# A change to a kernel

A Trainium2 kernel in Tile for eight cores. Each change is traced through the code before it is run; then its result is given, and at the end why.

## The inputs

From the reference program:

~~~python
kernel_name = 'mk_sandwich_d1_jaxref_r2_cc0a2e'
_drawn_inputs = setup_float32
def setup_float32(seed: int=0):
    np.random.seed(seed)
    _w = jnp.asarray
    def _L0_attn_setup():
        import jax, jax.numpy as jnp
        import numpy as np
        B, S, D = (8, 1024, 512)
        key = jax.random.key(0)
        x = jax.random.normal(key, (B, S, D), dtype=jnp.float32)
        return {'x': x}
    _L0_attn_in = _L0_attn_setup()
    def _L0_ffn_setup():
        import jax, jax.numpy as jnp
        import numpy as np
        NUM_EXPERTS = 8
        TOP_K = 2
        D_MODEL = 512
        EXPERT_CAP = 256
        B, S = (4, 1024)
        key = jax.random.key(0)
        ks = jax.random.split(key, 4)
        scale = 1.0 / np.sqrt(D_MODEL)
        x = jax.random.normal(ks[0], (B, S, D_MODEL), dtype=jnp.float32)
        gate_w = jax.random.normal(ks[1], (D_MODEL, NUM_EXPERTS), dtype=jnp.float32) * scale
        w1 = jax.random.normal(ks[2], (NUM_EXPERTS, D_MODEL, EXPERT_CAP), dtype=jnp.float32) * scale
        b1 = jnp.zeros((NUM_EXPERTS, EXPERT_CAP), dtype=jnp.float32)
        w2 = jax.random.normal(ks[3], (NUM_EXPERTS, EXPERT_CAP, D_MODEL), dtype=jnp.float32) * (1.0 / np.sqrt(EXPERT_CAP))
        b2 = jnp.zeros((NUM_EXPERTS, D_MODEL), dtype=jnp.float32)
        return {'x': x, 'gate_w': gate_w, 'w1': w1, 'b1': b1, 'w2': w2, 'b2': b2}
    _L0_ffn_in = _L0_ffn_setup()
    _d = {'L0_attn_x': _L0_attn_in['x'], 'L0_ffn_gate_w': _L0_ffn_in['gate_w'], 'L0_ffn_w1': _L0_ffn_in['w1'], 'L0_ffn_b1': _L0_ffn_in['b1'], 'L0_ffn_w2': _L0_ffn_in['w2'], 'L0_ffn_b2': _L0_ffn_in['b2']}
    _x0 = _d['L0_attn_x']
    _d['L0_attn_x'] = jax.random.normal(jax.random.fold_in(jax.random.key(0), 1), (8, 1024, 512), dtype=_x0.dtype)
    del _x0
    return _d
def setup_float32(seed=0):
    import zlib
    import numpy as np
    out = dict(_drawn_inputs(seed))
    spreads = {'L0_ffn_b1': (0.0, 0.1), 'L0_ffn_b2': (0.0, 0.1)}
    factors = {}
    for name, (base, spread) in spreads.items():
        noise = np.random.default_rng([zlib.crc32(name.encode()), seed]).standard_normal(out[name].shape)
        drawn = base * np.exp(spread * noise) if base else spread * noise
        out[name] = jnp.asarray(drawn.astype(out[name].dtype))
    for name, factor in factors.items():
        out[name] = (out[name] * factor).astype(out[name].dtype)
    return out
def setup_inputs():
    return {k: jnp.asarray(v).astype(jnp.bfloat16) for k, v in setup_float32(0).items()}
~~~

## The kernel

This version passes the check below.

~~~python
import contextlib
import concourse.bass as bass
from concourse import mybir
from concourse.libnrt import (
    PhysicalAddress,
    get_dma_mask_from_physical,
    logical_to_physical_core_id,
)
from concourse.masks import make_identity
ACT = mybir.ActivationFunctionType
ALU = mybir.AluOpType
AX = mybir.AxisListType
ET = mybir.EngineType
BF = mybir.dt.bfloat16
F32 = mybir.dt.float32
I32 = mybir.dt.int32
U32 = mybir.dt.uint32
EPS = 1e-5
NE = 8
D = 512
NT = 8
LIMIT = 128
def input_shard_spec():
    return {"L0_attn_x": (("core_a", "core_b", "hbm"), None, None)}
def kernel(tc, ins, outs):
    nc = tc.nc
    x, gw = ins["L0_attn_x"], ins["L0_ffn_gate_w"]
    w1, b1, w2, b2 = ins["L0_ffn_w1"], ins["L0_ffn_b1"], ins["L0_ffn_w2"], ins["L0_ffn_b2"]
    out = outs[0]
    V, A, G, T, S = nc.vector, nc.scalar, nc.gpsimd, nc.tensor, nc.sync
    groups = [[0, 1], [2, 3, 4], [5, 6, 7]]
    onchip = (0, 2)
    group_of = {i: n for n, g in enumerate(groups) for i in g}
    with (
        tc.tile_pool(name="const", bufs=1) as cp,
        tc.tile_pool(name="big", bufs=1) as bp,
        tc.tile_pool(name="work", bufs=3) as wp,
        tc.tile_pool(name="small", bufs=4) as sp,
        tc.tile_pool(name="dram", bufs=1, space=bass.MemoryType.DRAM) as dp,
        tc.psum_pool(name="ps1", bufs=1) as ps1,
        contextlib.ExitStack() as pools,
    ):
        recv = bp.tile([128, 7, NT, D], BF, name="recv")
        xs = bp.tile([128, NT, D], BF, name="xs")
        gws = cp.tile([128, 4, NE], BF, name="gws")
        b1s = cp.tile([128, NE, 2], BF, name="b1s")
        w1s = bp.tile([128, NE * 1024], BF, name="w1s")
        w2s = bp.tile([128, NE * 1024], BF, name="w2s")
        b2B = bp.tile([128, NE * D], BF, name="b2B")
        xg = [dp.tile([NE * 512, D], BF, name=f"xg{g}") for g in range(len(groups))]
        yg = [dp.tile([NE * 512, D], BF, name=f"yg{g}") for g in range(len(groups))]
        zt = cp.tile([128, D], BF, name="zt")
        G.memset(zt[:], 0.0)
        for t in range(NT):
            S.dma_start(out=xs[:, t, :], in_=x[0, t * 128:(t + 1) * 128, :])
        with nc.allow_non_contiguous_dma("small weights"):
            S.dma_start(out=gws[:], in_=gw.rearrange("(k p) e -> p k e", p=128))
            S.dma_start(out=b1s[:], in_=b1.rearrange("e (c p) -> p e c", p=128))
        x1 = bp.tile([128, NT, D], F32, name="x1")
        xT = x1[:, 0:4].rearrange("p a b -> p (a b)").bitcast(BF).rearrange("p (k t) -> p k t", k=4)
        for h in range(2):
            S.dma_start_transpose(out=xT[:, :, h * 512:(h + 1) * 512], in_=x[0, h * 512:(h + 1) * 512, :])
        def zero(g):
            S.dma_start(out=xg[g][0:1024, :].rearrange("(p r) d -> p r d", p=128),
                        in_=zt[:].unsqueeze(1).to_broadcast([128, 8, D]))
        for g in range(3):
            zero(g)
        for e in range(NE):
            S.dma_start(out=w1s[:, e * 1024:(e + 1) * 1024].rearrange("p (k h) -> p k h", k=4),
                        in_=w1[e].rearrange("(k p) h -> p k h", p=128))
        for e in range(NE):
            S.dma_start(out=w2s[:, e * 1024:(e + 1) * 1024].rearrange("p (c d) -> p c d", c=2),
                        in_=w2[e].rearrange("(c p) d -> p c d", p=128))
        S.dma_start(out=b2B[:], in_=b2[:, :].flatten().partition_broadcast(128))
        A.preload_act_table_set("natural_log_exp_and_others")
        eps = cp.tile([128, 1], F32, name="eps")
        G.memset(eps[:], EPS)
        ident = cp.tile([128, 128], BF, name="ident")
        make_identity(nc, ident[:])
        neg_half = cp.tile([128, 8], F32, name="neg_half")
        G.memset(neg_half[:], -0.5)
        ones_b = cp.tile([128, 128], BF, name="ones_b")
        G.memset(ones_b[:], 1.0)
        xnT = bp.tile([128, 4, 1024], BF, name="xnT")
        P = bp.tile([128, NT, 1024], BF, name="P")
        vhi = bp.tile([128, NT, D], BF, name="vhi")
        xth = xnT[:].rearrange("p k (a b) -> p (k a) b", a=2)
        ob = vhi
        mv0 = cp.tile([128, NT, 2], F32, name="mv0")
        r0 = cp.tile([128, NT], F32, name="r0")
        nb0 = cp.tile([128, NT], F32, name="nb0")
        xG = cp.tile([128, NT, NE], F32, name="xG")
        vG = cp.tile([128, NT, 2, NE], BF, name="vG")
        banks = [ps1.tile([128, 512], F32, name=f"bank{i}") for i in range(3)]
        turns = {"t": 0, "m": 0, "s": 0, "c": 0}
        def tp_turn(bank=None):
            turns["t"] += 1
            b = bank if bank is not None else turns["t"] % 2
            o = turns["t"] // 2 % 2 * 256 if bank is None else 0
            v = banks[b][:, o:o + 256]
            return v.bitcast(BF).rearrange("p (k c) -> p k c", k=4)
        def h_turn():
            turns["m"] += 1
            o = turns["m"] // 2 % 2 * 256
            return banks[turns["m"] % 2][:, o:o + 256].rearrange("p (a b) -> p a b", b=128)
        def m_turn(n, w, bank=None):
            if bank is not None:
                turns["c"] += 1
                o = 256 + turns["c"] % 8 * 32
                return banks[bank][:, o:o + n * w].rearrange("p (a b) -> p a b", b=w)
            turns["s"] += 1
            o = turns["s"] // 2 % 8 * 64
            return banks[turns["s"] % 2][:, o:o + n * w].rearrange("p (a b) -> p a b", b=w)
        upper = cp.tile([128, 128], BF, name="upper")
        G.affine_select(upper[:], ones_b[:], pattern=[[1, 128]], compare_op=ALU.is_gt, fill=0.0,
                        base=0, channel_multiplier=-1)
        iota8 = cp.tile([128, NE], F32, name="iota8")
        G.iota(iota8[:], pattern=[[1, NE]], base=0, channel_multiplier=0,
               allow_small_or_imprecise_dtypes=True)
        row = cp.tile([128, 1], F32, name="row")
        G.iota(row[:], pattern=[[1, 1]], base=-128, channel_multiplier=1, allow_small_or_imprecise_dtypes=True)
        b1f = cp.tile([128, NE * 2], F32, name="b1f")
        G.tensor_copy(b1f[:], b1s[:].rearrange("p e c -> p (e c)"))
        def stats(mv, src):
            st = sp.tile([128, 6], F32, name="st")
            V.bn_stats(st[:], src)
            V.bn_aggr(mv, st[:])
        def stats_pair(t0):
            p2 = slice(t0, t0 + 2)
            st = [sp.tile([128, 6], F32, name="st") for _ in range(2)]
            for q in range(2):
                V.bn_stats(st[q][:], xs[:, t0 + q, :])
            for q in range(2):
                V.bn_aggr(mv0[:, t0 + q, :], st[q][:])
            ve = sp.tile([128, 2], F32, name="ve")
            A.activation(ve[:], mv0[:, p2, 1], ACT.Ln, bias=eps[:])
            A.activation(r0[:, p2], ve[:], ACT.Exp, scale=-0.5)
        def norm_pair(t0):
            p2 = slice(t0, t0 + 2)
            if t0 < 4:
                V.scalar_tensor_tensor(nb0[:, p2], mv0[:, p2, 0], -1.0, r0[:, p2], ALU.mult, ALU.mult)
            xn = [wp.tile([128, D], BF, name="xn", bufs=4) for _ in range(2)]
            V.tensor_scalar(xn[0][:], xs[:, t0, :], mv0[:, t0, 0:1], r0[:, t0:t0 + 1], ALU.subtract, ALU.mult)
            if t0 < 4:
                A.activation(xn[1][:], xs[:, t0 + 1, :], ACT.Identity, bias=nb0[:, t0 + 1:t0 + 2],
                             scale=r0[:, t0 + 1:t0 + 2])
            else:
                V.tensor_scalar(xn[1][:], xs[:, t0 + 1, :], mv0[:, t0 + 1, 0:1], r0[:, t0 + 1:t0 + 2],
                                ALU.subtract, ALU.mult)
            for q in range(2):
                tp = tp_turn()
                for k in range(4):
                    T.transpose(tp[:, k, :], xn[q][:, k * 128:(k + 1) * 128], ident[:])
                A.copy(xnT[:, :, (t0 + q) * 128:(t0 + q + 1) * 128], tp)
                if t0 < 4:
                    spin(3)
        def spin(n):
            for _ in range(n):
                T.matmul(banks[2][:], lhsT=zt[:, 0:128], rhs=zt[:], start=True, stop=True)
        ps3 = pools.enter_context(tc.psum_pool(name="ps3", bufs=5))
        sc = {}
        def score(j, h):
            s = ps3.tile([128, D], F32, name="c")
            for k in range(4):
                T.matmul(s[:], lhsT=xnT[:, k, j * 128:(j + 1) * 128],
                         rhs=xnT[:, k, h * 512:(h + 1) * 512], start=(k == 0), stop=(k == 3))
            sc.setdefault(j, []).append(s)
        def gate_of_x(j):
            xgp = m_turn(1, NE)[:, 0]
            for k in range(4):
                for w in range(2):
                    T.matmul(xgp, lhsT=xT[:, k, j * 128:(j + 1) * 128], rhs=gcb[:, k, w, :],
                             start=(k == 0 and w == 0), stop=(k == 3 and w == 1))
            sc[j].append(xgp)
        def column(j):
            u = j - 2
            if u >= 0:
                sm = sc[u]
                a = sp.tile([128, 1], F32, name="a")
                vg = sp.tile([128, NE], F32, name="vg")
                V.tensor_tensor(a[:], sm[:, 0:1], sm[:, 1:2], ALU.add)
            if j < NT:
                s0, s1, xgp = sc[j]
                mh = sp.tile([128, 2], F32, name="mh")
                V.reduce_max(mh[:, 0:1], s0[:], axis=AX.X, negate=True)
            if u >= 0:
                V.reciprocal(a[:], a[:])
            if j < NT:
                V.reduce_max(mh[:, 1:2], s1[:], axis=AX.X, negate=True)
            if u >= 0:
                V.tensor_mul(a[:], a[:], r0[:, u:u + 1])
            if j < NT:
                nm = sp.tile([128, 1], F32, name="nm")
                V.tensor_tensor(nm[:], mh[:, 0:1], mh[:, 1:2], ALU.min)
            if u >= 0:
                V.tensor_scalar(vg[:], xG[:, u, :], a[:], None, ALU.mult)
            if j < NT:
                sm = sp.tile([128, 2], F32, name="sm")
                for h, sh in enumerate((s0, s1)):
                    A.activation(P[:, j, h * 512:(h + 1) * 512], sh[:], ACT.Exp, bias=nm[:], accum_out=sm[:, h:h + 1])
                A.copy(xG[:, j, :], xgp)
                sc[j] = sm
            if u >= 0:
                eng = G if u < 5 else V
                eng.tensor_scalar(vhi[:, u, :], xs[:, u, :], mv0[:, u, 0:1], a[:], ALU.subtract, ALU.mult)
                V.tensor_copy(vG[:, u, 0, :], vg[:])
                V.tensor_tensor(vG[:, u, 1, :], vg[:], vG[:, u, 0, :], ALU.subtract)
        gm = cp.tile([128, NE], F32, name="gm")
        gc = cp.tile([128, 4, NE], F32, name="gc")
        gcb = cp.tile([128, 4, 2, NE], BF, name="gcb")
        def gate_mean():
            for k in range(4):
                T.matmul(banks[2][:, 0:NE], lhsT=ones_b[:], rhs=gws[:, k, :], start=(k == 0), stop=(k == 3))
        def gate_weights():
            V.tensor_scalar(gm[:], banks[2][:, 0:NE], 1.0 / D, None, ALU.mult)
            V.tensor_tensor(gc[:], gws[:], gm[:].unsqueeze(1).to_broadcast([128, 4, NE]), ALU.subtract)
            V.tensor_copy(gcb[:, :, 0, :], gc[:])
            V.tensor_tensor(gcb[:, :, 1, :], gc[:], gcb[:, :, 0, :], ALU.subtract)
        with tc.manual_schedule(engines={ET.PE, ET.DVE, ET.Activation}):
            spin(11)
            stats_pair(0)
            stats_pair(2)
            norm_pair(0)
            stats_pair(4)
            norm_pair(2)
            stats_pair(6)
            gate_mean()
            norm_pair(4)
            score(0, 0)
            norm_pair(6)
            gate_weights()
            score(1, 0)
            score(2, 0)
            for j in range(NT):
                if j > 2:
                    score(j, 0)
                score(j, 1)
                gate_of_x(j)
                column(j)
            for j in (NT, NT + 1):
                column(j)
        nmx = cp.tile([128, NT], F32, name="nmx")
        V.tensor_scalar(nmx[:], mv0[:, :, 0], -1.0, None, ALU.mult)
        tws = cp.tile([128, NT], F32, name="tws")
        ew = cp.tile([128, NT], F32, name="ew")
        xslot = cp.tile([128, NT, 2], U32, name="xslot")
        pos = cp.tile([128, NT, 2], F32, name="pos")
        idf = cp.tile([128, NT, 2], F32, name="idf")
        past = cp.tile([128, NT, 2], F32, name="past")
        yslot = cp.tile([128, NT, 2], U32, name="yslot")
        selb = cp.tile([128, NT, NE], BF, name="selb")
        val = cp.tile([128, NT, NE], BF, name="val")
        oh = cp.tile([128, NT, 2, NE], BF, name="oh")
        mxs = cp.tile([128, NT, 8], F32, name="mxs")
        r2s = cp.tile([128, NT], F32, name="r2s")
        ctx = {}
        def context_mm(i0, j_outer=False, midway=None):
            c = [ps3.tile([128, D], F32, name="c") for _ in range(2)]
            m = m_turn(2, 2 * NE)
            def gate(q):
                sl = slice((i0 + q) * 128, (i0 + q + 1) * 128)
                for j in range(NT):
                    T.matmul(m[:, q, :], lhsT=P[:, j, sl], rhs=vG[:, j].rearrange("p a b -> p (a b)"),
                             start=(j == 0), stop=(j == NT - 1))
            def main(q, j):
                sl = slice((i0 + q) * 128, (i0 + q + 1) * 128)
                T.matmul(c[q][:], lhsT=P[:, j, sl], rhs=vhi[:, j, :], start=(j == 0), stop=(j == NT - 1))
            if j_outer:
                for j in range(NT):
                    main(0, j)
                    main(1, j)
                gate(0)
                gate(1)
            else:
                for q in range(2):
                    for j in range(NT):
                        main(q, j)
                    gate(q)
                    if q == 0 and midway:
                        midway()
            ctx[i0] = [c, m, sp.tile([128, 3], F32, name="vc")[:], sp.tile([128, 2], F32, name="rc"),
                       sp.tile([128, 2], F32, name="ss"), sp.tile([128, 2], F32, name="nbc")]
        def context_v(i0, q):
            c, m, vc, r, ss, nb = ctx[i0]
            if q == 0:
                sq = wp.tile([128, D], BF, name="sq", bufs=2)
                A.activation(sq[:], c[q][:], ACT.Square, scale=D ** -0.5, accum_out=vc[:, 0:1])
            else:
                stats(vc[:, 1:3], c[q][:])
        def rsqrt(out, v, scale, pool):
            if pool:
                G.tensor_scalar(v, v, scale, EPS, ALU.mult, ALU.add)
                G.tensor_tensor(out, v, neg_half[:, 0:2], ALU.pow)
            else:
                A.activation(v, v, ACT.Ln, bias=eps[:], scale=scale)
                A.activation(out, v, ACT.Exp, scale=-0.5)
        def warm():
            wt = sp.tile([128, 1], F32, name="wt", bufs=1)
            A.activation(wt[:], neg_half[:, 0:1], ACT.Gelu)
        def context_r(i0):
            c, m, vc, r, ss, nb = ctx[i0]
            rsqrt(r[:], vc[:, 0:3:2], 1.0, i0 == 6)
            if i0 == 6:
                mS = sp.tile([128, 2, 2 * NE], F32, name="mS", bufs=1)
                A.copy(mS[:], m)
                ctx[i0][1] = mS
        def context_x(i0):
            c, m, vc, r, ss, nb = ctx[i0]
            for q in range(2):
                i = i0 + q
                V.scalar_tensor_tensor(x1[:, i, :], c[q][:], r[:, q:q + 1], xs[:, i, :], ALU.mult, ALU.add)
                sq = wp.tile([128, D], BF, name="sq", bufs=2)
                A.activation(sq[:], x1[:, i, :], ACT.Square, bias=nmx[:, i:i + 1], accum_out=ss[:, q:q + 1])
        def context_r2(i0):
            c, m, vc, r, ss, nb = ctx[i0]
            p2 = slice(i0, i0 + 2)
            r2 = r2s[:, p2]
            rsqrt(r2, ss[:], 1.0 / D, i0 >= 4)
            eng = G if i0 >= 4 else V
            eng.tensor_tensor(nb[:], nmx[:, p2], r2, ALU.mult)
        def context_n(i0, qs=(0, 1)):
            nb = ctx[i0][5]
            for q in qs:
                A.activation(xth[:, i0 + q, :], x1[:, i0 + q, :], ACT.Identity, bias=nb[:, q:q + 1],
                             scale=r2s[:, i0 + q:i0 + q + 1])
        def context_g(i0):
            c, m, vc, r, ss, nb = ctx[i0]
            p2 = slice(i0, i0 + 2)
            lg = sp.tile([128, 2, NE], F32, name="lg")
            ix = sp.tile([128, 2, 8], U32, name="ix")
            for q in range(2):
                V.scalar_tensor_tensor(lg[:, q, :], m[:, q, 0:NE], r[:, q:q + 1], xG[:, i0 + q, :], ALU.mult, ALU.add)
            for q in range(2):
                V.scalar_tensor_tensor(lg[:, q, :], m[:, q, NE:], r[:, q:q + 1], lg[:, q, :], ALU.mult, ALU.add)
            for q in range(2):
                V.max(mxs[:, i0 + q, :], lg[:, q, :])
            for q in range(2):
                V.max_index(ix[:, q, :], mxs[:, i0 + q, :], lg[:, q, :])
            V.tensor_copy(idf[:, p2], ix[:, :, 0:2])
            G.tensor_scalar(past[:, p2], idf[:, p2], 256.0, 896.0 + 128 - LIMIT, ALU.mult, ALU.add)
            o = oh[:, p2]
            V.tensor_tensor(o.rearrange("p a b e -> p (a b) e"), iota8[:].unsqueeze(1).to_broadcast([128, 4, NE]),
                            idf[:, p2].rearrange("p a b -> p (a b)").unsqueeze(2).to_broadcast([128, 4, NE]),
                            ALU.is_equal)
            V.tensor_tensor(selb[:, p2, :], o[:, :, 0, :], o[:, :, 1, :], ALU.add)
        pres = {}
        def count_before(tiles):
            pre = m_turn(len(tiles), NE, 2)
            for q, i in enumerate(tiles):
                g = groups[group_of[i]]
                T.matmul(pre[:, q, :], lhsT=upper[:], rhs=selb[:, i, :], start=True, stop=(i == g[0]))
                for u in g[:g.index(i)]:
                    T.matmul(pre[:, q, :], lhsT=ones_b[:], rhs=selb[:, u, :], start=False, stop=(u == i - 1))
            pres[tiles[0]] = pre
        def slots(tiles):
            n, i0, pre = len(tiles), tiles[0], pres.pop(tiles[0])
            pt = slice(i0, i0 + n)
            V.scalar_tensor_tensor(val[:, pt], selb[:, pt], -128.0, pre, ALU.mult, ALU.add)
            pr = sp.tile([128, 2, 2, NE], F32, name="pr")
            for k in range(2):
                V.tensor_tensor(pr[:, 0:n, k, :], oh[:, pt, k, :], pre, ALU.mult)
            V.reduce_sum(pos[:, pt].rearrange("p a b -> p (a b)"),
                         pr[:, 0:n].rearrange("p a b e -> p (a b) e"), axis=AX.X)
            far = sp.tile([128, 2, 2], F32, name="far")
            V.scalar_tensor_tensor(far[:, 0:n], pos[:, pt], float(LIMIT), past[:, pt], ALU.is_ge, ALU.mult)
            near = sp.tile([128, 2, 2], F32, name="near")
            V.scalar_tensor_tensor(near[:, 0:n], idf[:, pt], 128.0, pos[:, pt], ALU.mult, ALU.add)
            V.tensor_add(xslot[:, pt], far[:, 0:n], near[:, 0:n])
            if any(group_of[i] not in onchip for i in tiles):
                G.tensor_scalar(yslot[:, pt], near[:, 0:n], 1023.0, None, ALU.min)
        scat = [[] for _ in groups]
        def scatter(i):
            gi = group_of[i]
            for k in range(2):
                ins_ = G.indirect_dma_start(
                    out=xg[gi][:, :], out_offset=bass.IndirectOffsetOnAxis(ap=xslot[:, i, k:k + 1], axis=0),
                    in_=xth[:, i, :], in_offset=None)
                for prev in scat[gi]:
                    tc.declare_no_dep(ins_.ins, prev.ins, reason="scatters write disjoint rows")
                scat[gi].append(ins_)
        dmx = cp.tile([128, NT, 8], F32, name="dmx")
        es = cp.tile([128, NT, 8], F32, name="es")
        def gate_probs(t0, t1):
            n = t1 - t0
            d = dmx[:, t0:t1]
            V.tensor_tensor(d, mxs[:, t0:t1], mxs[:, t0:t1, 0:1].to_broadcast([128, n, 8]), ALU.subtract)
            V.tensor_tensor(d, d, r2s[:, t0:t1].unsqueeze(2).to_broadcast([128, n, 8]), ALU.mult)
            A.activation(d, d, ACT.Tanh, scale=0.5)
            e = es[:, t0:t1]
            V.tensor_scalar(e, d, -1.0, 1.0, ALU.mult, ALU.add)
            V.reciprocal(e, e)
            V.scalar_tensor_tensor(e, d, 1.0, e, ALU.add, ALU.mult)
        def token_weights(t0, t1):
            se = sp.tile([128, NT], F32, name="se", bufs=1)
            V.reduce_sum(se[:, t0:t1], es[:, t0:t1], axis=AX.X)
            V.tensor_add(tws[:, t0:t1], es[:, t0:t1, 0], es[:, t0:t1, 1])
            V.reciprocal(tws[:, t0:t1], tws[:, t0:t1])
            V.tensor_mul(tws[:, t0:t1], tws[:, t0:t1], se[:, t0:t1])
            V.scalar_tensor_tensor(ew[:, t0:t1], tws[:, t0:t1], EPS, tws[:, t0:t1], ALU.mult, ALU.mult)
        state = {}
        xbs = {}
        yall = bp.tile([128, NE, D], BF, name="yall")
        ys = [yall, xs, yall]
        Pt = P[:].rearrange("p a b -> p (a b)")
        Q = 4
        xs0 = bp.tile([128, 2 * Q * D], BF, name="xs0")
        xst = [xs0[:], Pt[:, 0:2 * Q * D], Pt[:, 2 * Q * D:4 * Q * D]]
        def fetch(gi, h):
            xb = xst[gi][:, h * Q * D:(h + 1) * Q * D].rearrange("p (k t) -> p k t", k=4)
            S.dma_start_transpose(out=xb, in_=xg[gi][h * 512:(h + 1) * 512, :])
            for q in range(Q):
                xbs[gi, h * Q + q] = xb[:, :, q * 128:(q + 1) * 128]
        def stage_h(gi, b):
            xb = xbs.pop((gi, b))
            h = h_turn()
            for c2 in range(2):
                for k in range(4):
                    o = b * 1024 + k * 256 + c2 * 128
                    T.matmul(h[:, c2, :], lhsT=w1s[:, o:o + 128], rhs=xb[:, k, :], start=(k == 0), stop=(k == 3))
            hT = wp.tile([128, 2, 128], BF, name="hT", bufs=4)
            for c2 in range(2):
                A.activation(hT[:, c2, :], h[:, c2, :], ACT.Gelu, bias=b1f[:, b * 2 + c2:b * 2 + c2 + 1])
            state[gi, b] = hT
        def stage_y(gi, b):
            hT = state.pop((gi, b))
            y = ps3.tile([128, D], F32, name="c")
            ysb = ys[gi][:, b, :]
            for c2 in range(2):
                o = b * 1024 + c2 * 512
                T.matmul(y[:], lhsT=hT[:, c2, :], rhs=w2s[:, o:o + 512], start=(c2 == 0), stop=(c2 == 1))
            V.tensor_tensor(ysb, y[:], b2B[:, b * 512:(b + 1) * 512], ALU.add)
        def store(gi, h):
            S.dma_start(out=yg[gi][h * 512:(h + 1) * 512, :].rearrange("(q p) d -> p q d", p=128),
                        in_=ys[gi][:, h * 4:h * 4 + 4, :])
        selT = {}
        def select(i):
            bs = wp.tile([128, NE, 128], BF, name="bs", bufs=2)
            for h in range(2):
                bc = ps3.tile([128, 4, 128], F32, name="c")
                for e in range(4):
                    T.matmul(bc[:, e, :], lhsT=val[:, i, h * 4 + e:h * 4 + e + 1].to_broadcast([128, 128]),
                             rhs=ident[:], start=True, stop=True)
                A.copy(bs[:, h * 4:h * 4 + 4, :], bc[:])
            st = wp.tile([128, NE, 128], BF, name="selT")
            V.tensor_scalar(st[:], bs[:], row[:], None, ALU.is_equal)
            selT[i] = st
        def combine_pe(i, finish=True):
            st = selT.pop(i)
            f = ps3.tile([128, D], F32, name="c")
            for e in range(NE):
                T.matmul(f[:], lhsT=st[:, e, :], rhs=yall[:, e, :], start=(e == 0), stop=(e == NE - 1))
            if finish:
                finish_a(i, f[:])
            return f[:]
        over = []
        def count_all():
            cnt = m_turn(len(groups), NE, 2)
            for n, g in enumerate(groups):
                for u in g:
                    T.matmul(cnt[:, n, :], lhsT=ones_b[:], rhs=selb[:, u, :], start=(u == g[0]), stop=(u == g[-1]))
            over.append(cnt)
        def load_counts():
            cnt = over.pop()
            top = sp.tile([128, 1], F32, name="top", bufs=1)
            V.reduce_max(top[:], cnt, axis=AX.XY)
            ti = cp.tile([128, 1], I32, name="topi")
            V.tensor_copy(ti[:], top[:])
            over.append(ti)
        def load_all():
            _, vals = nc.values_load_multi_w_load_instructions(
                over[0][0:1, 0:1], engines=[ET.PE, ET.Activation, ET.DVE, ET.Pool, ET.SP], min_val=0, max_val=1024,
                skip_runtime_bounds_check_because="a count of at most 384")
            over.append(vals[0])
        def mend(*tiles):
            with tc.If(over[1] > LIMIT):
                for i in tiles:
                    dense_ffn(i)
        def dense_ffn(i):
            lo = banks[2][:, 0:256]
            hi = banks[2][:, 256:512]
            tp = lo.bitcast(BF).rearrange("p (k c) -> p k c", k=4)
            xd = xs0[:, 0:512].rearrange("p (k c) -> p k c", k=4)
            hd = xs0[:, 512:768].rearrange("p (k c) -> p k c", k=2)
            facc = xs0[:, 1024:2048].bitcast(F32)
            sf = sp.tile([128, NE], F32, name="sf", bufs=1)
            for k in range(4):
                T.transpose(tp[:, k, :], xth[:, i, k * 128:(k + 1) * 128], ident[:])
            V.tensor_copy(xd, tp)
            V.tensor_copy(sf[:], selb[:, i, :])
            V.memset(facc, 0.0)
            with tc.For_i(0, NE, 1) as e:
                h = lo.rearrange("p (a b) -> p a b", b=128)
                for c2 in range(2):
                    for k in range(4):
                        T.matmul(h[:, c2, :], lhsT=w1s[:, bass.ds(e * 1024 + (k * 256 + c2 * 128), 128)],
                                 rhs=xd[:, k, :], start=(k == 0), stop=(k == 3))
                for c2 in range(2):
                    A.activation(hd[:, c2, :], h[:, c2, :], ACT.Gelu, bias=b1f[:, bass.ds(e * 2 + c2, 1)])
                T.matmul(hi[:, 0:128], lhsT=selb[:, i, bass.ds(e, 1)].to_broadcast([128, 128]), rhs=ident[:],
                         start=True, stop=True)
                V.tensor_tensor(hd, hd, hi[:, 0:128].unsqueeze(1).to_broadcast([128, 2, 128]), ALU.mult)
                for q in range(2):
                    for c2 in range(2):
                        T.matmul(hi, lhsT=hd[:, c2, :], rhs=w2s[:, bass.ds(e * 1024 + (c2 * 512 + q * 256), 256)],
                                 start=(c2 == 0), stop=(c2 == 1))
                    V.tensor_tensor(facc[:, q * 256:(q + 1) * 256], facc[:, q * 256:(q + 1) * 256], hi, ALU.add)
                V.scalar_tensor_tensor(facc, b2B[:, bass.ds(e * D, D)], sf[:, bass.ds(e, 1)], facc, ALU.mult, ALU.add)
            finish_a(i, facc)
            finish_g(i, xs0[:, 2048:3072].bitcast(F32))
            finish_o(i)
        fin = {}
        def finish_a(i, f):
            mv = sp.tile([128, 2], F32, name="mvf")
            stats(mv[:], f)
            rr = sp.tile([128, 1], F32, name="rr")
            G.tensor_tensor(rr[:], mv[:, 1:2], ew[:, i:i + 1], ALU.add)
            G.tensor_tensor(rr[:], rr[:], neg_half[:, 0:1], ALU.pow)
            fin[i] = f, mv, rr
        def finish_g(i, g=None):
            f, mv, rr = fin[i]
            cc = sp.tile([128, 1], F32, name="cc")
            V.scalar_tensor_tensor(cc[:], mv[:, 0:1], -1.0, rr[:], ALU.mult, ALU.mult)
            if g is None:
                g = wp.tile([128, D], F32, name="g", bufs=2)[:]
            A.activation(g, f, ACT.Identity, bias=cc[:], scale=rr[:])
            fin[i] = g
        def finish_o(i):
            V.tensor_tensor(ob[:, i, :], fin.pop(i), x1[:, i, :], ALU.add)
        gathered = {}
        def gather(i):
            gi = group_of[i]
            ys = []
            for k in range(2):
                yk = wp.tile([128, D], BF, name=f"y{k}")
                G.indirect_dma_start(
                    out=yk[:], out_offset=None, in_=yg[gi][:, :],
                    in_offset=bass.IndirectOffsetOnAxis(ap=yslot[:, i, k:k + 1], axis=0))
                ys.append(yk)
            gathered[i] = ys
        def combine(i):
            ys = gathered.pop(i)
            f = wp.tile([128, D], BF, name="f", bufs=2)
            V.tensor_add(f[:], ys[0][:], ys[1][:])
            finish_a(i, f[:])
        started = []
        def root_of(arm):
            rank = arm.logical % 8
            return rank, logical_to_physical_core_id(arm.logical - rank, arm.node_id_4, trn_type="TRN2")
        def enter():
            cc = stack.enter_context(
                tc.collective(replica_groups=[list(range(8))], shared_outs=[recv[:]], sems=NT))
            started.append(cc)
        def send(tiles):
            cc = started[0]
            for arm in tc.SwitchCoreId([ET.Pool], n=128):
                rank, root = root_of(arm)
                if rank == 0 and len(started) == 1:
                    cc.wait_entry_barrier(synchronizes=[recv[:]])
                elif rank:
                    pa = PhysicalAddress.from_phys(root, node_id=arm.node_id_4)
                    for t in tiles:
                        cc.remote_dma(recv[:, rank - 1, t, :], ob[:, t, :], remote_sem=cc.sems[t],
                                      pid=pa.pnc, routing_id=pa.rid,
                                      dma_engine_mask=get_dma_mask_from_physical(arm.pa.phys, root))
            started.append(1)
        def collect(tiles):
            cc = started[0]
            for arm in tc.SwitchCoreId([ET.Pool, ET.SP], n=128):
                rank, root = root_of(arm)
                if rank == 0:
                    inc = 0
                    for r in range(1, 8):
                        ph = logical_to_physical_core_id(arm.logical + r, arm.node_id_4, trn_type="TRN2")
                        inc += bin(get_dma_mask_from_physical(ph, root)).count("1")
                    for t in tiles:
                        S.dma_start(out=out[0, t * 128:(t + 1) * 128, :], in_=ob[:, t, :])
                        cc.wait_inc(cc.sems[t], inc, acquire=[recv[:, :, t, :]])
                        S.dma_start(
                            out=out[1:8, t * 128:(t + 1) * 128, :].rearrange("r p d -> p r d"),
                            in_=recv[:, :, t, :])
        items = [(g, b) for g in range(len(groups)) for b in range(NE)]
        N = len(items)
        def do(*calls):
            return [(lambda f=f, a=a: f(*a)) for f, *a in calls]
        hooks = {0: do((context_n, 4, (1,)), (scatter, 4)),
                 1: do((context_x, 6), (context_r2, 6), (scatter, 5), (fetch, 1, 0), (fetch, 1, 1), (context_g, 6)),
                 2: do((context_n, 6, (0,))),
                 3: do((count_before, [6, 7]), (count_all,), (slots, [6, 7]), (load_counts,), (context_n, 6, (1,)),
                       (scatter, 6), (scatter, 7)),
                 4: do((select, 0)),
                 5: do((select, 1), (fetch, 2, 0), (fetch, 2, 1)),
                 7: do((gate_probs, 0, 8), (token_weights, 0, 8)),
                 10: do((load_all,),),
                 11: do((combine_pe, 0)),
                 12: do((finish_g, 0)),
                 13: do((store, 1, 0), (finish_o, 0), (mend, 0), (enter,), (send, [0])),
                 17: do((store, 1, 1), (combine_pe, 1), (collect, [0])),
                 18: do((finish_g, 1), (gather, 2), (gather, 3), (gather, 4)),
                 19: do((finish_o, 1), (mend, 1), (send, [1]), (collect, [1])),
                 20: do((select, 5)),
                 21: do((select, 6)),
                 22: do((combine, 2), (select, 7)),
                 23: do((finish_g, 2)),
                 N: do((finish_o, 2))}
        with contextlib.ExitStack() as stack:
            stack.enter_context(tc.manual_schedule(engines={ET.PE, ET.Pool, ET.SP, ET.DVE, ET.Activation}))
            context_mm(0, True)
            context_v(0, 0)
            context_v(0, 1)
            context_r(0)
            context_x(0)
            context_g(0)
            context_r2(0)
            context_mm(2)
            context_v(2, 0)
            context_n(0)
            context_v(2, 1)
            count_before([0, 1])
            slots([0, 1])
            scatter(0)
            scatter(1)
            fetch(0, 0)
            fetch(0, 1)
            context_r(2)
            context_x(2)
            context_g(2)
            context_r2(2)
            context_mm(4)
            context_v(4, 0)
            context_n(2)
            context_v(4, 1)
            count_before([2, 3])
            slots([2, 3])
            scatter(2)
            scatter(3)
            context_r(4)
            warm()
            context_x(4)
            context_g(4)
            context_mm(6)
            context_r2(4)
            context_v(6, 0)
            context_v(6, 1)
            context_r(6)
            context_n(4, (0,))
            count_before([4, 5])
            slots([4, 5])
            for n in range(N + 2):
                if n < N:
                    stage_h(*items[n])
                if n >= 2:
                    stage_y(*items[n - 2])
                for h in hooks.get(n, ()):
                    h()
            f5, f6, f7 = [combine_pe(i, False) for i in (5, 6, 7)]
            mend(2)
            send([2])
            collect([2])
            combine(3)
            finish_g(3)
            combine(4)
            finish_o(3)
            mend(3)
            send([3])
            collect([3])
            finish_g(4)
            finish_a(5, f5)
            finish_o(4)
            mend(4)
            send([4])
            collect([4])
            finish_g(5)
            finish_a(6, f6)
            finish_o(5)
            mend(5)
            send([5])
            collect([5])
            finish_g(6)
            finish_a(7, f7)
            finish_o(6)
            finish_g(7)
            finish_o(7)
            mend(6, 7)
            send([6])
            send([7])
            for i in (6, 7):
                collect([i])
~~~

## The check

Each version is built for the chip and then run in the instruction-level simulator with its race detector on. The run must end, and the outputs must be finite and agree with the reference within bounds. A version can fail by a data race, a semaphore race, a deadlock, NaN or inf, wrong values, a read of memory that it has not written, or a refusal by the build. The simulator fills memory that was never written with NaN and refuses most reads of bytes that still belong to an earlier tile. Tile gives a tile its slot at its first write; tiles of one tag take their slots in the order in which the code first writes them, while other ready work may be reordered; a deadlock over slots is found when the kernel is built. The race detector takes semaphore waits and drains, with what follows from them, as order. Queue order serves between TensorE's matmuls and transposes, except in the row-tile case below; on another engine it does not order a compute instruction's write after an earlier compute instruction's read, whatever the distance. It also counts as data races, when nothing orders them, two engines on one PSUM bank and 32-partition quadrant, reads included; two matmuls from different row tiles of one tiling mode into one bank and quadrant; and two Pool instructions in which different Q7 cores both read or both write the same 16 partitions, the cores being counted from each operand's start partition. A wait on an engine's compute instruction covers its earlier compute instructions. Most reads of SBUF or PSUM bytes last written under another tensor's name are refused, padding included.

## Change 1, to the kernel above

~~~diff
--- before.py
+++ after.py
@@ -398,6 +398,7 @@
             V.tensor_mul(tws[:, t0:t1], tws[:, t0:t1], se[:, t0:t1])
             V.scalar_tensor_tensor(ew[:, t0:t1], tws[:, t0:t1], EPS, tws[:, t0:t1], ALU.mult, ALU.mult)
         state = {}
+        gelus = []
         xbs = {}
         yall = bp.tile([128, NE, D], BF, name="yall")
         ys = [yall, xs, yall]
@@ -416,10 +417,13 @@
             for c2 in range(2):
                 for k in range(4):
                     o = b * 1024 + k * 256 + c2 * 128
-                    T.matmul(h[:, c2, :], lhsT=w1s[:, o:o + 128], rhs=xb[:, k, :], start=(k == 0), stop=(k == 3))
+                    mm = T.matmul(h[:, c2, :], lhsT=w1s[:, o:o + 128], rhs=xb[:, k, :], start=(k == 0), stop=(k == 3))
+                    for prev in gelus[-4:-2]:
+                        tc.declare_no_dep(mm.ins, prev.ins, reason="the other half of the bank")
             hT = wp.tile([128, 2, 128], BF, name="hT", bufs=4)
             for c2 in range(2):
-                A.activation(hT[:, c2, :], h[:, c2, :], ACT.Gelu, bias=b1f[:, b * 2 + c2:b * 2 + c2 + 1])
+                gelus.append(A.activation(hT[:, c2, :], h[:, c2, :], ACT.Gelu,
+                                          bias=b1f[:, b * 2 + c2:b * 2 + c2 + 1]))
             state[gi, b] = hT
         def stage_y(gi, b):
             hT = state.pop((gi, b))
~~~

### Trace

1. The diff by hunk.
   - Hunk 1 adds a Python list `gelus`. It has no buffer and no instruction.
   - Hunk 2, matmul side: each of the eight matmuls in `stage_h`, writing `h` in `banks[0]` or `banks[1]`, calls `tc.declare_no_dep` against the instructions in `gelus[-4:-2]`.
   - Hunk 2, Gelu side: the two `A.activation(... ACT.Gelu ...)` calls are appended to `gelus`. Their operands, the tag `hT` (bufs=4) and the semaphores written by hand are unchanged.

2. Which Gelus does the slice name? Each item appends two, after its matmuls. Item 0 sees an empty list, and item 1 sees two entries, so `[-4:-2]` is empty. Item 2 sees four and picks entries 0 and 1, the Gelus of item 0. Item 8 sees 16 and picks 12 and 13, item 6. Item 23 sees 46 and picks 42 and 43, item 21. So item n drops its edge to item n-2 only.

3. Which bytes are these? `h_turn` uses `o = turns["m"] // 2 % 2 * 256` and bank `turns["m"] % 2`, and only `stage_h` advances "m".
   - Item 0: m=1, bank 1, columns 0-255. Item 1: m=2, bank 0, 256-511.
   - Item 2: m=3, bank 1, 256-511. Item 3: m=4, bank 0, 0-255. Item 4: m=5, bank 1, 0-255.
   - Item 6: m=7, bank 1, 256-511. Item 8: m=9, bank 1, 0-255.
   - Item 21: m=22, bank 0, 256-511. Item 23: m=24, bank 0, 0-255.

   Items n and n-2 share a bank and use opposite halves; the stated reason "the other half of the bank" is true of the bytes.

4. Is reuse of the same half, item n-4, still ordered? In loop trip n-2, `stage_y(*items[n - 2])` handles item n-4; its matmul reads `hT`, so PE waits for both Gelus of n-4. That precedes `stage_h` of item n on PE. The bytes themselves are not overwritten early.

5. Could the start flags damage the neighbouring half? By the Trainium skill's PSUM page, a first matmul clears written bits, not data, over the whole bank and the quadrants. The groups of n-2 finished earlier in PE order, and Gelu only reads data. No value is lost by that.

6. Are disjoint halves enough for PE and ScalarE together? The Trainium skill's PSUM page says that two engines on one bank and 32-partition quadrant collide even at disjoint columns, and that hardware does not arbitrate. Both accesses cover all 128 partitions, so all four quadrants coincide. The check counts this as a data race. Order must therefore come from some other wait.

7. Does another wait put Gelu(n-2) before the matmuls of n? PE order around item 8 is: trip 6 `stage_h(6)`, `stage_y(4)`, no hook; trip 7 `stage_h(7)`, `stage_y(5)`, and hook 7, which is `gate_probs` and `token_weights` with no matmul; then `stage_h(8)`.
   - `stage_y(5)` waits for the Gelus of item 5, which precede Gelu(6) on ScalarE. A wait covers earlier instructions, not later ones.
   - Its `y` slot in `ps3` waits on older DVE readers, such as earlier `V.tensor_tensor(ysb, ...)` calls. Those follow Gelus of items already consumed, not item 6.
   - `stage_h(7)` is in bank 0; its remaining Gelu history is items 3 and older, since item 5 is declared away.
   - `xb` of item 8 comes from `fetch(1, 0)`, issued in trip 1, before Gelu(6) exists.

   The first wait on Gelu(6) is `stage_y(6)`, issued in trip 8 after `stage_h(8)`. So nothing orders the pair. Trip 2 is alike: `stage_h(2)` follows hook 0 and hook 1 with no PE consumer of Gelu(0).

8. Does any one of the eight matmuls keep the edge? The call sits inside the innermost `k` loop, so all of them drop it, including those of `c2 == 1`.

9. Remaining places: `hT` slots are still guarded by their ordinary tracking, bufs=4, with `state` consumed two trips later. The method takes the same `.ins` pair as in `scatter`. Bank 2 and `m_turn` regions are untouched. No space changes and no new operand appears.

10. Weighing: values would survive if the accesses merely overlapped in a plain memory, but bank 1 is written by PE and read by ScalarE with no wait between them at items 0 and 2, 6 and 8 and others. That lack of order is in the program, whatever the timing. The forecast is a PSUM bank race, first met at the early items of the expert loop.

Verdict before the run: it fails with a data race (chance of passing: 5 in 100).

### Result

The version failed with a data race.

~~~text
concourse.bass_interp.WorkerRaceCondition: Worker process crashed during simulation: 1 (exit code 1), 2 (exit code 1), 3 (exit code 1), 4 (exit code 1), 5 (exit code 1), 6 (exit code 1), 7 (exit code 1), 8 (exit code 1)
Worker 1 raised bass_rust.PsumBankConflict: PSUM bank conflict (core 0): PE WRITE(bank1_180) and the earlier Activation READ(bank1_180) both use PSUM bank 1, partitions 0-31, and nothing orders them: the earlier instruction is Activation instruction #70 and engine PE is only synchronized with Activation instructions through #68. Two engines may not access one 2048-byte PSUM bank within the same 32-partition quadrant at the same time, reads included and whether or not their bytes overlap (here partitions 0-127 on Activation and 0-127 on PE): the bank is one single-ported RAM per partition and t [cut]
Prior Instruction I-967 : ACT Activation wait:S[PE_88]>=333 out=[dt.bfloat16@hT_966_set:[[256, 128], [1, 128]]] in=[dt.float32@bank1_180_set:[[512, 128], [1, 128]], dt.float32@b1f_188_set:[[16, 128], [1, 1]], 1, 0] func=ActivationFunctionType.Gelu  update:S[Activation_88]++1 layer=timed_kernel
Current Instruction I-1018 :  PE Matmult out=[dt.float32@bank1_180_set+256:[[512, 128], [1, 128]]] in=[dt.bfloat16@xs0_629_set+256:[[4096, 128], [1, 128]], dt.bfloat16@w1s_115_set+2048:[[8192, 128], [1, 128]]] start_tensor_calc=True stop_tensor_calc=False tile_size=(128, 128) tile_position=(0, 0) ldweights=False  layer=timed_kernel
Prior Instruction Traceback:
File "kernel.py", line 654, in kernel
stage_h(*items[n])
File "kernel.py", line 425, in stage
~~~

## Trying a fix

Steps 6 and 7 found it: item 2 writes `bank1_180+256` (I-1018), Activation #70 (I-967) reads `bank1_180`, PE is synchronized through #68. The repair tried here puts items n and n-2 in different banks; `banks[2]` is idle often enough, and step 4's wait covers item n-3.

~~~diff
--- before.py
+++ after.py
@@ -103,5 +103,5 @@
             turns["m"] += 1
             o = turns["m"] // 2 % 2 * 256
-            return banks[turns["m"] % 2][:, o:o + 256].rearrange("p (a b) -> p a b", b=128)
+            return banks[turns["m"] % 3][:, o:o + 256].rearrange("p (a b) -> p a b", b=128)
         def m_turn(n, w, bank=None):
             if bank is not None:
@@ -420,5 +420,5 @@
                     mm = T.matmul(h[:, c2, :], lhsT=w1s[:, o:o + 128], rhs=xb[:, k, :], start=(k == 0), stop=(k == 3))
                     for prev in gelus[-4:-2]:
-                        tc.declare_no_dep(mm.ins, prev.ins, reason="the other half of the bank")
+                        tc.declare_no_dep(mm.ins, prev.ins, reason="another bank")
             hT = wp.tile([128, 2, 128], BF, name="hT", bufs=4)
             for c2 in range(2):
~~~

Items n and n-2 now never share a bank, so the declaration drops no needed order; item n-3 keeps its edge. No space is added. The new risk is `banks[2]`, shared with `count_before`, `count_all` and `dense_ffn`: each value there is read before the next item is written in program order, and those edges stay tracked. A declaration without an existing edge might be refused, which seems unlikely. Chance of passing: 88 in 100.

The patched version passed the check.

The remainder modulo 3 puts items n and n-2 in different banks, and the run shows that a declaration with no edge is accepted; the patched version was not run on a chip. "step 4's wait covers item n-3" is wrong: step 4 treats item n-4, and `stage_y` in trip n-1 covers item n-3. The patch cures the fault. The declarations are left idle, and items now share `banks[2]` with the counts, so item 4 waits for the `V.reduce_max` in `load_counts`.

## Why change 1 failed

Two engines may not use one PSUM bank and quadrant at once, disjoint columns included; the message and the Trainium skill's PSUM page both say so. Tile orders PE behind the Gelus because the bank is shared, and that tracked edge protected the passing kernel until `tc.declare_no_dep` dropped it. A chip would be harmed when the accesses overlap: the PSUM page reports an error and mostly wrong data for the reader.

The trace in hindsight. The forecast before the first run was right, by the true cause. Step 6 decided it with the bank rule, and step 7 showed that no other wait covers the pair; its remark on trip 2 is the reported pair. Step 7 has one false detail: the `y` slot "waits on older DVE readers". `select(0)` and `select(1)` also take tag "c" tiles, and counting five tiles back from the `y` of item 5 gives the second `bc` of `select(0)`, whose reader is `A.copy` on ScalarE. That copy is in trip 4, before the Gelus of item 6, so the conclusion stands. The failing run settles items 0 and 2; it says nothing of items 6 and 8. In the patched version those two are in different banks as well.

To carry over. When a change declares away a dependency between two engines' PSUM accesses because the columns differ, check whether both touch the same bank and quadrant, and look for another wait that orders that exact pair.
